# A change to a kernel

A Trainium2 kernel in Tile for eight cores. Each change is traced through the code before it is run; then its result is given, and at the end why.

## The inputs

From the reference program:

~~~python
kernel_name = 'mk_decoder_postln_d1_seqx_r4_565eb8'
~~~

The reference program's inputs, by name, type and shape, before any split over the cores:

~~~text
x: bfloat16 [8, 512, 256]
ctx_1024: bfloat16 [8, 512, 256]
L0_attn_Wq: bfloat16 [256, 256]
L0_attn_bq: bfloat16 [256]
L0_attn_Wk: bfloat16 [256, 64]
L0_attn_bk: bfloat16 [64]
L0_attn_Wv: bfloat16 [256, 64]
L0_attn_bv: bfloat16 [64]
L0_attn_Wo: bfloat16 [256, 256]
L0_attn_bo: bfloat16 [256]
L0_xattn_W_Q: bfloat16 [16, 256, 64]
L0_xattn_W_K: bfloat16 [16, 256, 64]
L0_xattn_W_V: bfloat16 [16, 256, 64]
L0_xattn_W_O: bfloat16 [16, 64, 256]
L0_xattn_b_Q: bfloat16 [16, 64]
L0_xattn_b_K: bfloat16 [16, 64]
L0_xattn_b_V: bfloat16 [16, 64]
L0_xattn_b_O: bfloat16 [256]
L0_ffn_gate_w: bfloat16 [256, 64]
L0_ffn_shared_gate_w: bfloat16 [256, 1]
L0_ffn_shared_gate_up_w: bfloat16 [256, 1024]
L0_ffn_shared_down_w: bfloat16 [512, 256]
L0_ffn_expert_gate_up_w: bfloat16 [64, 256, 256]
L0_ffn_expert_down_w: bfloat16 [64, 128, 256]
~~~

## The kernel

This version passes the check below.

~~~python
import numpy as np
import concourse.bass as bass
from concourse import mybir
BF = mybir.dt.bfloat16
F32 = mybir.dt.float32
I32 = mybir.dt.int32
AF = mybir.ActivationFunctionType
ALU = mybir.AluOpType
AX = mybir.AxisListType.X
GROUPS = [list(range(8))]
MAGIC = 12582912.0
_ALL = ("core_a", "core_b", "hbm")
DUMP = None
def input_shard_spec():
    return {
        "x": (_ALL, None, None),
        "ctx_1024": (_ALL, None, None),
        "L0_ffn_expert_gate_up_w": (_ALL, None, None),
        "L0_ffn_expert_down_w": (_ALL, None, None),
    }
def _constants():
    p = np.arange(128)
    ident = np.eye(128, dtype=np.float32)
    negge = -(p[:, None] >= p[None, :]).astype(np.float32)
    ones = np.ones((128, 128), np.float32)
    reset = np.ones((128, 8, 32), np.float32)
    reset[:, :, 0] = 0
    iolo = np.broadcast_to(np.arange(16)[:, None], (16, 8)).reshape(1, 128)
    iohi = np.broadcast_to(np.arange(8)[:, None], (8, 8)).reshape(1, 64)
    tval = np.broadcast_to(np.arange(32)[:, None], (32, 64)).reshape(1, 2048)
    dmask = (p[:, None] % 8 == np.arange(8)[None, :]).astype(np.float32)
    lomask = (p[:, None] // 8 == np.arange(16)[None, :]).astype(np.float32)
    e128 = np.broadcast_to((128 * np.arange(8))[:, None], (8, 32)).reshape(1, 256)
    own = 128 * np.arange(8)[None, :] + p[:, None] + 128
    pcol = p[:, None].astype(np.float32)
    parts = dict(ident=ident, negge=negge, ones=ones, dmask=dmask, lomask=lomask,
                 iolo=np.broadcast_to(iolo, (128, 128)), iohi=np.broadcast_to(iohi, (128, 64)),
                 tval=np.broadcast_to(tval, (128, 2048)))
    parts32 = dict(reset=reset.reshape(128, 256), e128=np.broadcast_to(e128, (128, 256)), own=own, pcol=pcol,
                   ident=ident)
    return parts, parts32
def kernel(tc, ins, outs):
    nc = tc.nc
    import ml_dtypes
    from contextlib import ExitStack
    V, S, G, T, SY = nc.vector, nc.scalar, nc.gpsimd, nc.tensor, nc.sync
    out = outs[0]
    I = lambda n: ins[n]
    with ExitStack() as es:
        cp = es.enter_context(tc.tile_pool(name="const", bufs=1))
        wk = es.enter_context(tc.tile_pool(name="work", bufs=2))
        att = ExitStack()
        apool = att.enter_context(tc.tile_pool(name="attn", bufs=1))
        cur = {"p": apool}
        keep = {"x2r", "x2b", "x2T", "gw", "sgu", "sdn", "egu", "edn", "zeros", "nhalf", "k16", "k32"}
        pp = att.enter_context(tc.tile_pool(name="probs", bufs=6))
        ps = es.enter_context(tc.tile_pool(name="ps_s", bufs=2, space=bass.MemoryType.PSUM))
        pa = es.enter_context(tc.tile_pool(name="ps_a", bufs=2, space=bass.MemoryType.PSUM))
        pfl = es.enter_context(tc.tile_pool(name="ps_f", bufs=1, space=bass.MemoryType.PSUM))
        pc = es.enter_context(tc.tile_pool(name="ps_c", bufs=1, space=bass.MemoryType.PSUM))
        class _Alternate:
            n = 0
            def tile(self, shape, dt, name):
                self.n += 1
                return (pfl, pc)[self.n % 2].tile(shape, dt, name=name)
        pm = _Alternate()
        dr = es.enter_context(tc.tile_pool(name="dram", bufs=1, space=bass.MemoryType.DRAM))
        def ct(name, shape, dt=BF):
            return (cp if name in keep else cur["p"]).tile(shape, dt, name=name)
        def load(name, shape, src, dt=BF, eng=None):
            t = ct(name, shape, dt)
            (eng or SY).dma_start(out=t[:], in_=src)
            return t
        def dump(name, ap):
            if DUMP is not None:
                DUMP(nc, name, ap)
        c16, c32 = _constants()
        n16 = sum(v.shape[1] for v in c16.values())
        n32 = sum(v.shape[1] for v in c32.values())
        cat16 = np.concatenate([np.asarray(v, np.float32) for v in c16.values()], 1).astype(ml_dtypes.bfloat16)
        cat32 = np.concatenate([np.asarray(v, np.float32) for v in c32.values()], 1).astype(np.float32)
        keep.update({"gw", "zeros"})
        d16 = nc.inline_tensor(cat16, name="cat16")
        d32 = nc.inline_tensor(cat32, name="cat32")
        k16 = ct("k16", [128, n16])
        k32 = ct("k32", [128, n32], F32)
        x_sb = load("x_sb", [128, 4, 256], I("x")[:, :, :].rearrange("o (i p) h -> p (o i) h", p=128))
        S.dma_start(out=k16[:, 0:128], in_=d16[:, 0:128])
        warm = ct("warm", [1, 1], F32)
        V.memset(warm[:], 0.0)
        S.activation(out=warm[:], in_=warm[:], func=AF.Exp)
        wq = load("wq", [128, 2, 256], I("L0_attn_Wq")[:, :].rearrange("(a p) n -> p a n", p=128))
        wkk = load("wkk", [128, 2, 64], I("L0_attn_Wk")[:, :].rearrange("(a p) n -> p a n", p=128), eng=S)
        wv = load("wv", [128, 2, 64], I("L0_attn_Wv")[:, :].rearrange("(a p) n -> p a n", p=128), eng=S)
        K16, o = {}, 0
        for k, v in c16.items():
            K16[k] = k16[:, o:o + v.shape[1]]
            o += v.shape[1]
        K32, o = {}, 0
        for k, v in c32.items():
            K32[k] = k32[:, o:o + v.shape[1]]
            o += v.shape[1]
        ident = K16["ident"]
        br = ct("br", [32, 128])
        G.memset(br[:], 0.0)
        G.dma_start(out=br[0:4, :].rearrange("g (h c) -> g h c", c=32)[:, :, 0:16],
                    in_=I("L0_attn_bq")[:].rearrange("(h g d) -> g h d", h=4, g=4))
        G.dma_start(out=br[4:5, :].rearrange("g (h c) -> g h c", c=32)[:, :, 0:16],
                    in_=I("L0_attn_bk")[:].rearrange("(g h d) -> g h d", g=1, h=4))
        br2 = ct("br2", [32, 128])
        G.memset(br2[:], 0.0)
        wqp = ct("wqp", [128, 2, 4, 4, 32])
        G.memset(wqp[:].bitcast(mybir.dt.uint32), 0)
        wkp = ct("wkp", [128, 2, 4, 32])
        G.memset(wkp[:].bitcast(mybir.dt.uint32), 0)
        bv = load("bv", [128, 64], I("L0_attn_bv")[:].partition_broadcast(128), eng=G)
        kTp = ct("kTp", [128, 4, 512])
        G.memset(kTp[:].bitcast(mybir.dt.uint32), 0)
        KT = ct("KT", [128, 16, 512])
        S.dma_start(out=br2[0:8, :], in_=I("L0_xattn_b_Q")[:, :].rearrange("(a b) e -> a (b e)", b=2))
        S.dma_start(out=br2[8:16, :], in_=I("L0_xattn_b_K")[:, :].rearrange("(a b) e -> a (b e)", b=2))
        c_sb = load("c_sb", [128, 4, 256], I("ctx_1024")[:, :, :].rearrange("o (i p) h -> p (o i) h", p=128))
        bo = load("bo", [128, 256], I("L0_attn_bo")[:].partition_broadcast(128), eng=G)
        WK = ct("WK", [128, 2, 16, 64])
        for a in range(2):
            SY.dma_start(out=WK[:, a], in_=I("L0_xattn_W_K")[:, a * 128:(a + 1) * 128, :].rearrange("h p e -> p h e"))
        wo = load("wo", [128, 2, 256], I("L0_attn_Wo")[:, :].rearrange("(a p) n -> p a n", p=128))
        WV = ct("WV", [128, 2, 16, 64])
        for a in range(2):
            SY.dma_start(out=WV[:, a], in_=I("L0_xattn_W_V")[:, a * 128:(a + 1) * 128, :].rearrange("h p e -> p h e"))
        bV = load("bV", [128, 1024], I("L0_xattn_b_V")[:, :].rearrange("h e -> (h e)").partition_broadcast(128), eng=G)
        WQ = ct("WQ", [128, 2, 16, 64])
        for a in range(2):
            SY.dma_start(out=WQ[:, a], in_=I("L0_xattn_W_Q")[:, a * 128:(a + 1) * 128, :].rearrange("h p e -> p h e"))
        for hf in range(2):
            G.memset(KT[64 - 64 * hf:128 - 64 * hf, :, :].rearrange("p (a b) k -> p a b k", b=2)[:, :, hf, :], 0.0)
        WO = load("WO", [128, 8, 256], I("L0_xattn_W_O")[:, :, :].rearrange("(a b) e d -> (b e) a d", b=2))
        bO = load("bO", [128, 256], I("L0_xattn_b_O")[:].partition_broadcast(128), eng=G)
        gw = ct("gw", [128, 2, 65])
        SY.dma_start(out=gw[:, :, 0:64], in_=I("L0_ffn_gate_w")[:, :].rearrange("(a p) n -> p a n", p=128))
        with nc.allow_non_contiguous_dma(reason="256 elements"):
            SY.dma_start(out=gw[:, :, 64:65], in_=I("L0_ffn_shared_gate_w")[:, :].rearrange("(a p) n -> p a n", p=128))
        sgu = load("sgu", [128, 2, 1024], I("L0_ffn_shared_gate_up_w")[:, :].rearrange("(a p) n -> p a n", p=128))
        sdn = load("sdn", [128, 4, 256], I("L0_ffn_shared_down_w")[:, :].rearrange("(a p) n -> p a n", p=128))
        SY.dma_start(out=k32[:], in_=d32[:, :])
        SY.dma_start(out=k16[:, 128:], in_=d16[:, 128:])
        egu = load("egu", [128, 8, 2, 256], I("L0_ffn_expert_gate_up_w")[:, :, :].rearrange("e (a p) n -> p e a n", p=128))
        edn = load("edn", [128, 8, 256], I("L0_ffn_expert_down_w")[:, :, :].rearrange("e p n -> p e n"))
        ydram = dr.tile([4096, 256], BF, name="ydram")
        xtab = dr.tile([4096, 256], BF, name="xtab")
        zeros = ct("zeros", [128, 2048])
        G.memset(zeros[:].bitcast(mybir.dt.uint32), 0)
        for j in range(4):
            SY.dma_start(out=ydram[:].rearrange("(j p r) h -> j p (r h)", j=4, p=128)[j], in_=zeros[:])
        nhalf = ct("nhalf", [128, 4], F32)
        V.memset(nhalf[:], -0.5)
        def layernorm(src, dsts, name):
            st = wk.tile([128, 6], F32, name=name + "_st")
            V.bn_stats(out=st[:], in_=src)
            mv = wk.tile([128, 2], F32, name=name + "_mv")
            V.bn_aggr(out=mv[:], in_=st[:])
            ve = wk.tile([128, 1], F32, name=name + "_ve")
            V.tensor_scalar(out=ve[:], in0=mv[:, 1:2], scalar1=1e-5, scalar2=None, op0=ALU.add)
            rs = wk.tile([128, 1], F32, name=name + "_rs")
            G.tensor_tensor(out=rs[:], in0=ve[:], in1=nhalf[:, 0:1], op=ALU.pow)
            for d in dsts:
                V.tensor_scalar(out=d, in0=src, scalar1=mv[:, 0:1], scalar2=rs[:], op0=ALU.subtract, op1=ALU.mult)
        xT = ct("xT", [128, 2, 512])
        cT = ct("cT", [128, 2, 512])
        bcols = ct("bcols", [128, 32], F32)
        bcol2 = ct("bcol2", [128, 32], F32)
        qT = ct("qT", [128, 4, 512])
        va = ct("va", [128, 4, 4, 17])
        V.memset(va[:, :, :, 16:17], 1.0)
        xb = ct("xb", [128, 4, 256], F32)
        x1r = ct("x1r", [128, 4, 256], F32)
        x1T = ct("x1T", [128, 2, 512])
        VA = ct("VA", [128, 4, 16, 65])
        V.memset(VA[:, :, :, 64:65], 1.0)
        QT = ct("QT", [128, 8, 512])
        Z2 = ct("Z2", [128, 4, 16, 64])
        x2r = ct("x2r", [128, 4, 256], F32)
        x2b = ct("x2b", [128, 4, 256])
        x2T = ct("x2T", [128, 2, 512])
        rl = ct("rl", [128, 2, 4, 16, 1], F32)
        def transpose_in(src, dst, a, pool, act=False):
            t = pool.tile([128, 512], BF, name="m")
            for i in range(4):
                T.transpose(t[:, i * 128:(i + 1) * 128], src[:, i, a * 128:(a + 1) * 128], ident)
            if act:
                S.activation(out=dst[:, a, :], in_=t[:], func=AF.Copy)
            else:
                V.tensor_copy(out=dst[:, a, :], in_=t[:])
        def bias2():
            t = pc.tile([128, 32], BF, name="m")
            T.transpose(t[:], br2[:], ident[0:32, 0:32])
            V.tensor_copy(out=bcol2[:], in_=t[:])
        def q1proj(g, hf, pool, act=False):
            t = pool.tile([128, 256], F32, name="m")
            for a in range(2):
                T.matmul(t[:], wqp[:, a, g, :, :], xT[:, a, hf * 256:(hf + 1) * 256], start=a == 0, stop=a == 1)
            o = qT[:, g, hf * 256:(hf + 1) * 256]
            if act:
                S.activation(out=o, in_=t[:], func=AF.Identity, bias=bcols[:, g:g + 1])
            else:
                V.tensor_scalar(out=o, in0=t[:], scalar1=bcols[:, g:g + 1], scalar2=None, op0=ALU.add)
        def v1proj():
            t = pc.tile([128, 4, 64], F32, name="m")
            for kb in range(4):
                for a in range(2):
                    T.matmul(t[:, kb, :], xT[:, a, kb * 128:(kb + 1) * 128], wv[:, a, :], start=a == 0, stop=a == 1)
            V.tensor_tensor(out=va[:, :, :, 0:16], in0=t[:].rearrange("p k (h d) -> p k h d", h=4),
                            in1=bv[:].rearrange("p (o h d) -> p o h d", o=1, h=4).to_broadcast([128, 4, 4, 16]), op=ALU.add)
        open_ = {}
        def kproj(hp, a, pool):
            if a == 0:
                open_["k", hp] = pool.tile([128, 512], F32, name="m")
            t = open_["k", hp]
            T.matmul(t[:], WK[:, a, 2 * hp:2 * hp + 2, :], cT[:, a, :], start=a == 0, stop=a == 1)
            if a == 1:
                kt = wk.tile([128, 512], BF, name="kt")
                V.tensor_scalar(out=kt[:], in0=t[:], scalar1=bcol2[:, 8 + hp:9 + hp], scalar2=None, op0=ALU.add)
                for h2 in range(2):
                    r = slice(64 * h2, 64 * h2 + 64)
                    G.tensor_copy(out=KT[r, 2 * hp + h2, :], in_=kt[r, :])
        def vproj(kb, hf, a, pool):
            if a == 0:
                open_["v", kb, hf] = pool.tile([128, 512], F32, name="m")
            t = open_["v", kb, hf]
            T.matmul(t[:], cT[:, a, kb * 128:(kb + 1) * 128], WV[:, a, 8 * hf:8 * hf + 8, :], start=a == 0, stop=a == 1)
            if a == 1:
                V.tensor_tensor(out=VA[:, kb, 8 * hf:8 * hf + 8, 0:64], in0=t[:].rearrange("p (h e) -> p h e", e=64),
                                in1=bV[:, hf * 512:(hf + 1) * 512].rearrange("p (h e) -> p h e", e=64), op=ALU.add)
        def qproj(q0, n, part, half, pool):
            m = 512 // n
            if half == 0:
                open_["q", q0, part] = pool.tile([128, m, n], F32, name="m")
            t = open_["q", q0, part]
            for j in range(half * m // 2, (half + 1) * m // 2):
                hp = part * m + j
                for a in range(2):
                    T.matmul(t[:, j, :], WQ[:, a, 2 * hp:2 * hp + 2, :], x1T[:, a, q0:q0 + n], start=a == 0, stop=a == 1)
            if half == 1:
                V.tensor_tensor(out=QT[:, part * m:part * m + m, q0:q0 + n], in0=t[:],
                                in1=bcol2[:, part * m:part * m + m].rearrange("p (j o) -> p j o", o=1).to_broadcast([128, m, n]), op=ALU.add)
        acc1 = {}
        class Step1:
            lag = 0
            def __init__(self, tiles, g, h0):
                self.tiles, self.g, self.h0 = tiles, g, h0
                self.nq, self.nh = 128 * len(tiles), 2 // len(tiles)
            def scores(self):
                q0 = self.tiles[0] * 128
                st = ps.tile([128, self.nh, 4, self.nq], F32, name="s")
                for h in range(self.nh):
                    for kb in range(4):
                        T.matmul(st[:, h, kb, :], kTp[:, self.h0 + h, kb * 128:(kb + 1) * 128], qT[:, self.g, q0:q0 + self.nq], start=True, stop=True)
                self.p = pp.tile([128, self.nh, 4, self.nq], BF, name="p")
                S.activation(out=self.p[:], in_=st[:], func=AF.Exp, scale=0.25)
            def values(self):
                if self.g == 0 and self.h0 == 0:
                    for i in self.tiles:
                        acc1[i] = pa.tile([128, 272], F32, name="acc")
                for h in range(self.nh):
                    c = (self.g * 4 + self.h0 + h) * 17
                    for n_, i in enumerate(self.tiles):
                        for kb in range(4):
                            T.matmul(acc1[i][:, c:c + 17], self.p[:, h, kb, n_ * 128:(n_ + 1) * 128], va[:, kb, self.h0 + h, :],
                                     start=kb == 0, stop=kb == 3)
        class Step2:
            lag = 1
            def __init__(self, tiles, hp):
                self.tiles, self.hp = tiles, hp
                self.base = tiles[0] * 128
                self.pieces, o = [], 0
                for kb in range(tiles[-1] + 1):
                    q0 = max(0, kb * 128 - self.base)
                    self.pieces.append((kb, q0, 128 * len(tiles) - q0, o))
                    o += 128 * len(tiles) - q0
                self.o = o
            def scores(self):
                st = ps.tile([128, 2, 512], F32, name="s")
                self.p = p = pp.tile([128, 2, 512], BF, name="p")
                for h2 in range(2):
                    for kb, q0, n, c in self.pieces:
                        T.matmul(st[:, h2, c:c + n], KT[:, 2 * self.hp + h2, kb * 128:(kb + 1) * 128],
                                 QT[:, self.hp, self.base + q0:self.base + q0 + n], start=True, stop=True)
                S.activation(out=p[:, :, 0:self.o], in_=st[:, :, 0:self.o], func=AF.Exp, scale=0.125)
                for kb, q0, n, c in self.pieces:
                    d = kb * 128 - self.base
                    if d >= 0:
                        b = c + d - q0
                        G.affine_select(out=p[:, :, b:b + 128], in_=p[:, :, b:b + 128], pattern=[[0, 2], [1, 128]],
                                        compare_op=ALU.is_ge, fill=0.0, base=0, channel_multiplier=-1)
            def values(self):
                nt = len(self.tiles)
                per = 2 // nt
                if self.hp % per == 0:
                    acc1["c"] = pa.tile([128, nt, 2 * per, 65], F32, name="acc")
                acc = acc1["c"]
                for h2 in range(2):
                    hl = (self.hp % per) * 2 + h2
                    for n_, i in enumerate(self.tiles):
                        for kb, q0, n, c in self.pieces[:i + 1]:
                            b = c + n_ * 128 - q0
                            T.matmul(acc[:, n_, hl, :], self.p[:, h2, b:b + 128], VA[:, kb, 2 * self.hp + h2, :], start=kb == 0, stop=kb == i)
                if self.hp % per == per - 1:
                    h0 = 2 * (self.hp - per + 1)
                    t0 = self.tiles[0]
                    r = rl[:, 1, t0:t0 + nt, h0:h0 + 2 * per, :]
                    V.reciprocal(out=r, in_=acc[:, :, :, 64:65])
                    V.tensor_tensor(out=Z2[:, t0:t0 + nt, h0:h0 + 2 * per, :], in0=acc[:, :, :, 0:64],
                                    in1=r.to_broadcast([128, nt, 2 * per, 64]), op=ALU.mult)
        tmp = {}
        def post1a(i):
            a3 = acc1[i][:].rearrange("p (h c) -> p h c", c=17)
            V.reciprocal(out=rl[:, 0, i], in_=a3[:, :, 16:17])
            z = wk.tile([128, 16, 16], BF, name="z1")
            V.tensor_tensor(out=z[:], in0=a3[:, :, 0:16], in1=rl[:, 0, i].to_broadcast([128, 16, 16]), op=ALU.mult)
            zf = z[:].rearrange("p h d -> p (h d)")
            t = pc.tile([128, 2, 128], BF, name="m")
            for a in range(2):
                T.transpose(t[:, a, :], zf[:, a * 128:(a + 1) * 128], ident)
            tmp["zT", i] = wk.tile([128, 2, 128], BF, name="zT1")
            V.tensor_copy(out=tmp["zT", i][:], in_=t[:])
        def post1b(i):
            o_ = pc.tile([128, 256], F32, name="m")
            for a in range(2):
                T.matmul(o_[:], tmp["zT", i][:, a, :], wo[:, a, :], start=a == 0, stop=a == 1)
            pre = wk.tile([128, 256], F32, name="pre")
            V.tensor_tensor(out=pre[:], in0=o_[:], in1=xb[:, i, :], op=ALU.add)
            tmp["x", i] = wk.tile([128, 256], BF, name="x1b")
            layernorm(pre[:], [tmp["x", i][:], x1r[:, i, :]], "ln1")
            G.tensor_tensor(out=x1r[:, i, :], in0=x1r[:, i, :], in1=bO[:], op=ALU.add)
        def post1c(i):
            t = pc.tile([128, 2, 128], BF, name="m")
            for a in range(2):
                T.transpose(t[:, a, :], tmp["x", i][:, a * 128:(a + 1) * 128], ident)
            V.tensor_copy(out=x1T[:, :, i * 128:(i + 1) * 128], in_=t[:])
        def post2a(i):
            zf = Z2[:, i, :, :].rearrange("p h e -> p (h e)")
            t = pc.tile([128, 8, 128], BF, name="m")
            for a in range(8):
                T.transpose(t[:, a, :], zf[:, a * 128:(a + 1) * 128], ident)
            tmp["zT", i] = wk.tile([128, 8, 128], BF, name="zT2")
            V.tensor_copy(out=tmp["zT", i][:], in_=t[:])
        def post2b(i):
            o_ = pc.tile([128, 256], F32, name="m")
            for a in range(8):
                T.matmul(o_[:], tmp["zT", i][:, a, :], WO[:, a, :], start=a == 0, stop=a == 7)
            pre = wk.tile([128, 256], F32, name="pre")
            V.tensor_tensor(out=pre[:], in0=o_[:], in1=x1r[:, i, :], op=ALU.add)
            layernorm(pre[:], [x2b[:, i, :], x2r[:, i, :]], "ln1")
        def post2c(i):
            t = pc.tile([128, 2, 128], BF, name="m")
            for a in range(2):
                T.transpose(t[:, a, :], x2b[:, i, a * 128:(a + 1) * 128], ident)
            V.tensor_copy(out=x2T[:, :, i * 128:(i + 1) * 128], in_=t[:])
        fill = {}
        def at(n, f, *a):
            fill.setdefault(n, []).append((f, a))
        at(0, q1proj, 1, 0, pc)
        at(1, q1proj, 2, 0, pfl)
        at(2, q1proj, 3, 0, pc)
        at(2, transpose_in, c_sb, cT, 0, pfl)
        at(3, transpose_in, c_sb, cT, 1, pc)
        at(3, bias2)
        for g in range(4):
            at(5 + 2 * g, q1proj, g, 1, pc)
        def halves(n, f, *a):
            at(n, f, *a, 0, pfl)
            at(n + 1, f, *a, 1, pfl)
        for i in range(6):
            halves(4 + 2 * i, kproj, i)
        halves(16, vproj, 0, 0)
        halves(18, vproj, 1, 0)
        for i in range(6, 8):
            halves(20 + 2 * i - 12, kproj, i)
        for i in range(4):
            halves(24 + 2 * i, qproj, 0, 256, i)
        halves(32, vproj, 0, 1)
        halves(34, vproj, 1, 1)
        halves(36, qproj, 256, 128, 0)
        halves(38, qproj, 256, 128, 1)
        halves(40, vproj, 2, 0)
        halves(42, qproj, 384, 128, 0)
        halves(44, vproj, 2, 1)
        halves(46, qproj, 384, 128, 1)
        halves(48, vproj, 3, 0)
        halves(50, vproj, 3, 1)
        for i, (a_, b_, c_) in enumerate(((16, 18, 21), (17, 19, 22), (24, 26, 29), (32, 34, 37))):
            at(a_, post1a, i)
            at(b_, post1b, i)
            at(c_, post1c, i)
        for i, (a_, b_, c_) in enumerate(((43, 44, 47), (45, 46, 49), (51, 52, 55))):
            at(a_, post2a, i)
            at(b_, post2b, i)
            at(c_, post2c, i)
        steps = [Step1([0, 1], g, h) for g in range(4) for h in range(4)]
        steps += [Step1([i], g, h) for i in (2, 3) for g in range(4) for h in (0, 2)]
        steps += [Step2(tl, hp) for tl in ([0, 1], [2], [3]) for hp in range(8)]
        with tc.manual_schedule(engines={mybir.EngineType.PE}):
            for a in range(2):
                V.tensor_copy(out=wqp[:, a, :, :, 0:16], in_=wq[:, a, :].rearrange("p (h g d) -> p g h d", h=4, g=4))
            V.tensor_copy(out=wkp[:, :, :, 0:16], in_=wkk[:].rearrange("p a (h d) -> p a h d", h=4))
            t = pa.tile([128, 32], BF, name="acc")
            transpose_in(x_sb, xT, 0, pfl)
            transpose_in(x_sb, xT, 1, pc, True)
            T.transpose(t[:], br[:], ident[0:32, 0:32])
            V.tensor_copy(out=bcols[:], in_=t[:])
            tk = pa.tile([128, 512], F32, name="acc")
            for a in range(2):
                T.matmul(tk[:], wkp[:, a, :, :], xT[:, a, :], start=a == 0, stop=a == 1)
            def kpad(h):
                r = slice(32 * h, 32 * h + 32)
                V.tensor_scalar(out=kTp[r, h, :], in0=tk[r, :], scalar1=bcols[r, 4:5], scalar2=None, op0=ALU.add)
            kpad(0)
            q1proj(0, 0, pfl, True)
            for h in range(1, 4):
                kpad(h)
            steps[0].scores()
            v1proj()
            steps[1].scores()
            for i in range(4):
                G.tensor_tensor(out=xb[:, i, :], in0=x_sb[:, i, :], in1=bo[:], op=ALU.add)
            late = []
            for n, s_ in enumerate(steps):
                if n + 2 < len(steps):
                    steps[n + 2].scores()
                if s_.lag:
                    late.append(s_)
                    if len(late) > 2:
                        late.pop(0).values()
                else:
                    s_.values()
                for f, a in fill.get(n, ()):
                    f(*a)
            for s_ in late:
                s_.values()
            post2a(3)
            post2b(3)
            post2c(3)
        dump("x2", x2r[:])
        att.close()
        cur["p"] = es.enter_context(tc.tile_pool(name="moe", bufs=1, reuse_waits="tile"))
        lg = pa.tile([128, 4, 65], F32, name="acc")
        for i in range(4):
            for a in range(2):
                T.matmul(lg[:, i, :], x2T[:, a, i * 128:(i + 1) * 128], gw[:, a, :], start=a == 0, stop=a == 1)
        m8 = ct("m8", [128, 4, 8], F32)
        for i in range(4):
            V.max(out=m8[:, i, :], in_=lg[:, i, 0:64])
        lm = ct("lm", [128, 4, 64], F32)
        V.tensor_tensor(out=lm[:], in0=lg[:, :, 0:64], in1=m8[:, :, 0:1].to_broadcast([128, 4, 64]), op=ALU.subtract)
        ex = ct("ex", [128, 4, 64], F32)
        S.activation(out=ex[:], in_=lm[:], func=AF.Exp)
        mk = ct("mk", [128, 4, 64], F32)
        V.tensor_tensor(out=mk[:], in0=lg[:, :, 0:64], in1=m8[:, :, 7:8].to_broadcast([128, 4, 64]), op=ALU.is_ge)
        V.tensor_tensor(out=ex[:], in0=ex[:], in1=mk[:], op=ALU.mult)
        sm = ct("sm", [128, 4, 1], F32)
        V.tensor_reduce(out=sm[:], in_=ex[:], axis=AX, op=ALU.add)
        V.reciprocal(out=sm[:], in_=sm[:])
        V.tensor_tensor(out=ex[:], in0=ex[:], in1=sm[:].to_broadcast([128, 4, 64]), op=ALU.mult)
        wen = ct("wen", [128, 4, 64], F32)
        V.scalar_tensor_tensor(out=wen[:], in0=mk[:], scalar=-1.0, in1=ex[:], op0=ALU.add, op1=ALU.add)
        sgl = ct("sgl", [128, 4, 1], F32)
        V.tensor_copy(out=sgl[:], in_=lg[:, :, 64:65])
        wT = ct("wT", [64, 512], F32)
        t = pm.tile([64, 512], F32, name="m")
        for i in range(4):
            T.transpose(t[:, i * 128:(i + 1) * 128], wen[:, i, :], K32["ident"])
        V.tensor_copy(out=wT[:], in_=t[:])
        wr = ct("wr", [8, 8, 512], F32)
        with tc.collective(replica_groups=GROUPS, shared_outs=[wr[:], xtab[:]], sems=2) as cc:
            n1 = cc.remote_dma_broadcast_einops(wr[:], wT[:], remote_sem=cc.sems[0], rearrange="R (S e) t -> S e R t")
            n2 = cc.remote_dma_broadcast_einops(xtab[:].rearrange("(r p i) h -> r p (i h)", r=8, p=128),
                                                x2b[:].rearrange("p i h -> p (i h)"), remote_sem=cc.sems[1], repeat="R p f -> S R p f")
            cc.wait_inc(cc.sems[0], n1, acquire=[wr[:]])
            cc.wait_inc(cc.sems[1], n2, acquire=[xtab[:]])
        act_s = ct("act_s", [128, 4, 512])
        for f in range(4):
            st = ps.tile([128, 2, 512], F32, name="s")
            for u in range(2):
                for a in range(2):
                    T.matmul(st[:, u, :], sgu[:, a, u * 512 + f * 128:u * 512 + (f + 1) * 128], x2T[:, a, :], start=a == 0, stop=a == 1)
            sg = wk.tile([128, 512], F32, name="sg")
            S.activation(out=sg[:], in_=st[:, 0, :], func=AF.Silu)
            V.tensor_tensor(out=act_s[:, f, :], in0=st[:, 1, :], in1=sg[:], op=ALU.mult)
        sgs = ct("sgs", [128, 4, 1], F32)
        S.activation(out=sgs[:], in_=sgl[:], func=AF.Sigmoid)
        base = ct("base", [128, 4, 256], F32)
        for i in range(4):
            t = pm.tile([128, 256], F32, name="m")
            for f in range(4):
                T.matmul(t[:], act_s[:, f, i * 128:(i + 1) * 128], sdn[:, f, :], start=f == 0, stop=f == 3)
            V.scalar_tensor_tensor(out=base[:, i, :], in0=t[:], scalar=sgs[:, i, :], in1=x2r[:, i, :], op0=ALU.mult, op1=ALU.add)
        dump("base", base[:])
        wt = pa.tile([128, 32, 8], F32, name="acc")
        for q in range(32):
            T.transpose(wt[:, q, :], wr[:, q // 4, (q % 4) * 128:(q % 4 + 1) * 128], K32["ident"][0:8, 0:8])
        wb = ct("wb", [128, 32, 8])
        V.tensor_copy(out=wb[:], in_=wt[:])
        mask = ct("mask", [128, 8, 32])
        V.tensor_scalar(out=mask[:], in0=wt[:].rearrange("p q e -> p e q"), scalar1=0.0, scalar2=None, op0=ALU.is_ge)
        mflat = mask[:].rearrange("p e q -> p (e q)")
        cu = pm.tile([128, 2, 256], F32, name="m")
        T.matmul(cu[:, 0, :], K16["ones"], mflat, start=True, stop=True)
        T.matmul(cu[:, 1, :], K16["negge"], mflat, start=True, stop=True)
        sc = ct("sc", [128, 256], F32)
        V.tensor_tensor_scan(out=sc[:], data0=K32["reset"], data1=cu[:, 0, :], initial=0.0, op0=ALU.mult, op1=ALU.add)
        pos = ct("pos", [128, 8, 32], F32)
        pf = pos[:].rearrange("p e q -> p (e q)")
        V.tensor_tensor(out=pf, in0=cu[:, 1, :], in1=sc[:], op=ALU.add)
        V.scalar_tensor_tensor(out=pf, in0=mflat, scalar=-4096.0, in1=pf, op0=ALU.mult, op1=ALU.add)
        V.tensor_scalar(out=pf, in0=pf, scalar1=4096.0, scalar2=None, op0=ALU.add)
        hi = ct("hi", [128, 8, 32], F32)
        hf_ = hi[:].rearrange("p e q -> p (e q)")
        V.tensor_scalar(out=hf_, in0=pf, scalar1=-7.5, scalar2=0.0625, op0=ALU.add, op1=ALU.mult)
        hb = ct("hb", [128, 32, 8])
        V.tensor_scalar(out=hf_, in0=hf_, scalar1=MAGIC, scalar2=MAGIC, op0=ALU.add, op1=ALU.subtract)
        V.tensor_copy(out=hb[:], in_=hi[:].rearrange("p e q -> p q e"))
        lob = ct("lob", [128, 32, 8])
        V.scalar_tensor_tensor(out=lob[:], in0=hi[:].rearrange("p e q -> p q e"), scalar=-16.0,
                               in1=pos[:].rearrange("p e q -> p q e"), op0=ALU.mult, op1=ALU.add)
        key = ct("key", [128, 8, 32], F32)
        kf = key[:].rearrange("p e q -> p (e q)")
        V.tensor_scalar(out=kf, in0=pf, scalar1=128.0, scalar2=8192.0, op0=ALU.is_ge, op1=ALU.mult)
        V.tensor_tensor(out=kf, in0=kf, in1=pf, op=ALU.add)
        V.tensor_tensor(out=kf, in0=kf, in1=K32["e128"], op=ALU.add)
        L = ct("L", [128, 32], F32)
        V.tensor_reduce(out=L[:], in_=key[:].rearrange("p e q -> p q e"), axis=AX, op=ALU.min)
        eh = ct("eh", [128, 32], F32)
        V.tensor_scalar(out=eh[:], in0=L[:], scalar1=-63.5, scalar2=1.0 / 128, op0=ALU.add, op1=ALU.mult)
        V.tensor_scalar(out=eh[:], in0=eh[:], scalar1=MAGIC, scalar2=MAGIC, op0=ALU.add, op1=ALU.subtract)
        chh = ct("chh", [128, 32], F32)
        V.scalar_tensor_tensor(out=chh[:], in0=eh[:], scalar=-128.0, in1=L[:], op0=ALU.mult, op1=ALU.add)
        hv = ct("hv", [128, 2, 32, 8])
        V.tensor_scalar(out=hv[:, 0, :, :], in0=eh[:].rearrange("p (q o) -> p q o", o=1).to_broadcast([128, 32, 8]),
                        scalar1=1.0, scalar2=None, op0=ALU.add)
        V.tensor_copy(out=hv[:, 1, :, :], in_=chh[:].rearrange("p (q o) -> p q o", o=1).to_broadcast([128, 32, 8]))
        ohl = ct("ohl", [128, 32, 16, 8])
        V.tensor_tensor(out=ohl[:], in0=lob[:].rearrange("p q (o e) -> p q o e", o=1).to_broadcast([128, 32, 16, 8]),
                        in1=K16["iolo"].rearrange("p (o l e) -> p o l e", o=1, l=16).to_broadcast([128, 32, 16, 8]), op=ALU.is_equal)
        oh = ct("oh", [128, 32, 8, 8])
        V.tensor_tensor(out=oh[:], in0=hb[:].rearrange("p q (o e) -> p q o e", o=1).to_broadcast([128, 32, 8, 8]),
                        in1=K16["iohi"].rearrange("p (o l e) -> p o l e", o=1, l=8).to_broadcast([128, 32, 8, 8]), op=ALU.is_equal)
        rhs = ct("rhs", [128, 5, 32, 64])
        of = oh[:].rearrange("p q l e -> p (q l e)")
        S.activation(out=rhs[:, 0].rearrange("p q f -> p (q f)"), in_=of, func=AF.Copy, scale=K32["pcol"])
        V.tensor_tensor(out=rhs[:, 1].rearrange("p q f -> p (q f)"), in0=of, in1=K16["tval"], op=ALU.mult)
        for v, src in ((2, wb[:]), (3, hv[:, 0]), (4, hv[:, 1])):
            V.tensor_tensor(out=rhs[:, v].rearrange("p q (l e) -> p q l e", l=8), in0=oh[:],
                            in1=src.rearrange("p q (o e) -> p q o e", o=1).to_broadcast([128, 32, 8, 8]), op=ALU.mult)
        ix = pm.tile([128, 5, 8, 8], F32, name="m")
        for q in range(32):
            T.matmul(ix[:].rearrange("p v l e -> p v (l e)"), ohl[:, q], rhs[:, :, q, :], start=q == 0, stop=q == 31)
        dm = ct("dm", [128, 40, 8], F32)
        V.tensor_tensor(out=dm[:], in0=ix[:].rearrange("p v l e -> p (v l) e"),
                        in1=K16["dmask"].rearrange("p (o e) -> p o e", o=1).to_broadcast([128, 40, 8]), op=ALU.mult)
        red = ct("red", [128, 40, 1], F32)
        V.tensor_reduce(out=red[:], in_=dm[:], axis=AX, op=ALU.add)
        lh2 = ct("lh2", [128, 40, 16])
        V.tensor_tensor(out=lh2[:], in0=red[:].to_broadcast([128, 40, 16]),
                        in1=K16["lomask"].rearrange("p (o l) -> p o l", o=1).to_broadcast([128, 40, 16]), op=ALU.mult)
        mt = pm.tile([128, 5, 8], F32, name="m")
        for v in range(5):
            T.matmul(mt[:, v, :], lh2[:, v * 8:(v + 1) * 8, :], K16["dmask"], start=True, stop=True)
        meta = ct("meta", [128, 5, 8], F32)
        V.tensor_copy(out=meta[:], in_=mt[:])
        dump("meta", meta[:])
        rr = ct("rr", [128, 8], F32)
        V.tensor_scalar(out=rr[:], in0=meta[:, 1, :], scalar1=-1.5, scalar2=0.25, op0=ALU.add, op1=ALU.mult)
        V.tensor_scalar(out=rr[:], in0=rr[:], scalar1=MAGIC, scalar2=MAGIC, op0=ALU.add, op1=ALU.subtract)
        V.scalar_tensor_tensor(out=rr[:], in0=rr[:], scalar=508.0, in1=meta[:, 1, :], op0=ALU.mult, op1=ALU.add)
        V.scalar_tensor_tensor(out=rr[:], in0=meta[:, 0, :], scalar=4.0, in1=rr[:], op0=ALU.mult, op1=ALU.add)
        rowi = ct("rowi", [128, 8], I32)
        V.tensor_copy(out=rowi[:], in_=rr[:])
        hc = ct("hc", [128, 8], F32)
        V.scalar_tensor_tensor(out=hc[:], in0=meta[:, 3, :], scalar=128.0, in1=meta[:, 4, :], op0=ALU.mult, op1=ALU.add)
        ish = ct("ish", [128, 8], F32)
        V.tensor_tensor(out=ish[:], in0=hc[:], in1=K32["own"], op=ALU.is_equal)
        V.scalar_tensor_tensor(out=ish[:], in0=ish[:], scalar=-65536.0, in1=rr[:], op0=ALU.mult, op1=ALU.add)
        V.tensor_scalar(out=ish[:], in0=ish[:], scalar1=65536.0, scalar2=None, op0=ALU.add)
        scat = ct("scat", [128, 8], I32)
        V.tensor_copy(out=scat[:], in_=ish[:])
        dump("rowi", rowi[:])
        dump("scat", scat[:])
        io = ct("io", [128, 1024], mybir.dt.int16)
        G.iota(io[:], pattern=[[1, 1024]], base=128, channel_multiplier=0, allow_small_or_imprecise_dtypes=True)
        cmb = ct("cmb", [128, 8, 1024])
        xs = ct("xs", [128, 8, 256])
        xsT = ct("xsT", [128, 8, 2, 128])
        oe = ct("oe", [128, 8, 256])
        for e in range(8):
            G.indirect_dma_start(out=xs[:, e, :], out_offset=None, in_=xtab[:],
                                 in_offset=bass.IndirectOffsetOnAxis(ap=rowi[:, e:e + 1], axis=0))
        for e in range(8):
            V.tensor_scalar(out=cmb[:, e, 0:128 * (e + 1)], in0=io[:, 0:128 * (e + 1)], scalar1=hc[:, e:e + 1], scalar2=meta[:, 2, e:e + 1],
                            op0=ALU.is_equal, op1=ALU.mult)
        for eg in range(2):
            gps = ps.tile([128, 2, 4, 128], F32, name="s")
            for e4 in range(4):
                e = eg * 4 + e4
                t = pm.tile([128, 2, 128], BF, name="m")
                for a in range(2):
                    T.transpose(t[:, a, :], xs[:, e, a * 128:(a + 1) * 128], ident)
                V.tensor_copy(out=xsT[:, e], in_=t[:])
                for u in range(2):
                    for a in range(2):
                        T.matmul(gps[:, u, e4, :], egu[:, e, a, u * 128:(u + 1) * 128], xsT[:, e, a, :], start=a == 0, stop=a == 1)
            sg = wk.tile([128, 512], F32, name="sg")
            S.activation(out=sg[:], in_=gps[:, 0].rearrange("p e c -> p (e c)"), func=AF.Silu)
            ac = wk.tile([128, 4, 128], BF, name="ac")
            V.tensor_tensor(out=ac[:].rearrange("p e c -> p (e c)"), in0=gps[:, 1].rearrange("p e c -> p (e c)"), in1=sg[:], op=ALU.mult)
            for e4 in range(4):
                e = eg * 4 + e4
                t = pm.tile([128, 256], F32, name="m")
                T.matmul(t[:], ac[:, e4, :], edn[:, e, :], start=True, stop=True)
                S.activation(out=oe[:, e, :], in_=t[:], func=AF.Copy)
        yh = ct("yh", [128, 8, 256])
        scs = []
        for h in range(7, -1, -1):
            t = pa.tile([128, 256], F32, name="acc")
            for e in range(h, 8):
                T.matmul(t[:], cmb[:, e, h * 128:(h + 1) * 128], oe[:, e, :], start=e == h, stop=e == 7)
            V.tensor_copy(out=yh[:, h, :], in_=t[:])
            sc_ = G.indirect_dma_start(out=ydram[:], out_offset=bass.IndirectOffsetOnAxis(ap=scat[:, h:h + 1], axis=0),
                                       in_=yh[:, h, :], in_offset=None, bounds_check=4095, oob_is_err=False)
            for q in scs:
                tc.declare_no_dep(sc_.ins, q.ins, reason="rows are disjoint")
            scs.append(sc_)
        ya = ct("ya", [128, 8, 2, 2, 256])
        yin = ydram[:].rearrange("(s p i) h -> (s p) (i h)", s=8, p=128)
        with tc.collective(replica_groups=GROUPS, shared_outs=[ya[:]], sems=2) as cc:
            ns = []
            for j in range(2):
                ns.append(cc.remote_dma_broadcast_einops(ya[:, :, j].rearrange("p r i h -> p r (i h)"), yin[:, j * 512:(j + 1) * 512],
                                                         remote_sem=cc.sems[j], rearrange="R (S p) f -> S p R f"))
                for q in scs:
                    tc.add_manual_dep(cc.last_trigger.ins, q.ins.name,
                                      mybir.DependencyInfo(mybir.DependencyClass.Sync, mybir.DependencyReason.DATA), reason="scattered rows")
            for j in range(2):
                cc.wait_inc(cc.sems[j], ns[j], acquire=[ya[:, :, j]])
        fin = ct("fin", [128, 2, 2, 256])
        fall = ct("fall", [128, 8, 2, 2, 256])
        fsem = []
        for j in range(2):
            t = pa.tile([128, 512], F32, name="acc")
            for r in range(8):
                T.matmul(t[:], ident, ya[:, r, j].rearrange("p i h -> p (i h)"), start=r == 0, stop=r == 7)
            bj = base[:, 2 * j:2 * j + 2, :]
            V.tensor_tensor(out=bj, in0=t[:].rearrange("p (i h) -> p i h", i=2), in1=bj, op=ALU.add)
            st = wk.tile([128, 2, 6], F32, name="l3s")
            mv = wk.tile([128, 2, 2], F32, name="l3m")
            for i in range(2):
                V.bn_stats(out=st[:, i], in_=bj[:, i, :])
                V.bn_aggr(out=mv[:, i], in_=st[:, i])
            ve = wk.tile([128, 2, 1], F32, name="l3v")
            V.tensor_scalar(out=ve[:], in0=mv[:, :, 1:2], scalar1=1e-5, scalar2=None, op0=ALU.add)
            rs = wk.tile([128, 2, 1], F32, name="l3r")
            G.tensor_tensor(out=rs[:], in0=ve[:], in1=nhalf[:, 0:2].rearrange("p (i o) -> p i o", o=1), op=ALU.pow)
            for i in range(2):
                V.tensor_scalar(out=fin[:, j, i], in0=bj[:, i, :], scalar1=mv[:, i, 0:1], scalar2=rs[:, i], op0=ALU.subtract, op1=ALU.mult)
        with tc.collective(replica_groups=GROUPS, shared_outs=[fall[:]], sems=2) as cc:
            ns = []
            for j in range(2):
                ns.append(cc.remote_dma_broadcast_einops(fall[:, :, j].rearrange("p r i h -> p r (i h)"), fin[:, j].rearrange("p i h -> p (i h)"),
                                                         remote_sem=cc.sems[j], repeat="R p f -> S p R f"))
            for j in range(2):
                cc.wait_inc(cc.sems[j], ns[j], acquire=[fall[:, :, j]])
        for j in range(2):
            for r in range(8):
                (SY if r % 2 else S).dma_start(out=out[r].rearrange("(j i p) h -> j p i h", p=128, i=2)[j], in_=fall[:, r, j])
~~~

## The check

Each version is built for the chip and then run in the instruction-level simulator with its race detector on. The run must end, and the outputs must be finite and agree with the reference within bounds. A version can fail by a data race, a semaphore race, a deadlock, NaN or inf, wrong values, a read of memory that it has not written, or a refusal by the build. The simulator fills memory that was never written with NaN and refuses most reads of bytes that still belong to an earlier tile. Tile gives a tile its slot at its first write; tiles of one tag take their slots in the order in which the code first writes them, while other ready work may be reordered; a deadlock over slots is found when the kernel is built. The race detector takes semaphore waits and drains, with what follows from them, as order. Queue order serves between TensorE's matmuls and transposes, except in the row-tile case below; on another engine it does not order a compute instruction's write after an earlier compute instruction's read, whatever the distance. It also counts as data races, when nothing orders them, two engines on one PSUM bank and 32-partition quadrant, reads included; two matmuls from different row tiles of one tiling mode into one bank and quadrant; and two Pool instructions in which different Q7 cores both read or both write the same 16 partitions, the cores being counted from each operand's start partition. A wait on an engine's compute instruction covers its earlier compute instructions. Most reads of SBUF or PSUM bytes last written under another tensor's name are refused, padding included.

## Change 1, to the kernel above

~~~diff
--- before.py
+++ after.py
@@ -56,14 +56,7 @@
         pp = att.enter_context(tc.tile_pool(name="probs", bufs=6))
         ps = es.enter_context(tc.tile_pool(name="ps_s", bufs=2, space=bass.MemoryType.PSUM))
         pa = es.enter_context(tc.tile_pool(name="ps_a", bufs=2, space=bass.MemoryType.PSUM))
-        pfl = es.enter_context(tc.tile_pool(name="ps_f", bufs=1, space=bass.MemoryType.PSUM))
-        pc = es.enter_context(tc.tile_pool(name="ps_c", bufs=1, space=bass.MemoryType.PSUM))
-        class _Alternate:
-            n = 0
-            def tile(self, shape, dt, name):
-                self.n += 1
-                return (pfl, pc)[self.n % 2].tile(shape, dt, name=name)
-        pm = _Alternate()
+        pm = es.enter_context(tc.tile_pool(name="ps_m", bufs=2, space=bass.MemoryType.PSUM))
         dr = es.enter_context(tc.tile_pool(name="dram", bufs=1, space=bass.MemoryType.DRAM))
         def ct(name, shape, dt=BF):
             return (cp if name in keep else cur["p"]).tile(shape, dt, name=name)
@@ -192,7 +185,7 @@
             else:
                 V.tensor_copy(out=dst[:, a, :], in_=t[:])
         def bias2():
-            t = pc.tile([128, 32], BF, name="m")
+            t = pm.tile([128, 32], BF, name="m")
             T.transpose(t[:], br2[:], ident[0:32, 0:32])
             V.tensor_copy(out=bcol2[:], in_=t[:])
         def q1proj(g, hf, pool, act=False):
@@ -205,7 +198,7 @@
             else:
                 V.tensor_scalar(out=o, in0=t[:], scalar1=bcols[:, g:g + 1], scalar2=None, op0=ALU.add)
         def v1proj():
-            t = pc.tile([128, 4, 64], F32, name="m")
+            t = pm.tile([128, 4, 64], F32, name="m")
             for kb in range(4):
                 for a in range(2):
                     T.matmul(t[:, kb, :], xT[:, a, kb * 128:(kb + 1) * 128], wv[:, a, :], start=a == 0, stop=a == 1)
@@ -318,13 +311,13 @@
             z = wk.tile([128, 16, 16], BF, name="z1")
             V.tensor_tensor(out=z[:], in0=a3[:, :, 0:16], in1=rl[:, 0, i].to_broadcast([128, 16, 16]), op=ALU.mult)
             zf = z[:].rearrange("p h d -> p (h d)")
-            t = pc.tile([128, 2, 128], BF, name="m")
+            t = pm.tile([128, 2, 128], BF, name="m")
             for a in range(2):
                 T.transpose(t[:, a, :], zf[:, a * 128:(a + 1) * 128], ident)
             tmp["zT", i] = wk.tile([128, 2, 128], BF, name="zT1")
             V.tensor_copy(out=tmp["zT", i][:], in_=t[:])
         def post1b(i):
-            o_ = pc.tile([128, 256], F32, name="m")
+            o_ = pm.tile([128, 256], F32, name="m")
             for a in range(2):
                 T.matmul(o_[:], tmp["zT", i][:, a, :], wo[:, a, :], start=a == 0, stop=a == 1)
             pre = wk.tile([128, 256], F32, name="pre")
@@ -333,43 +326,43 @@
             layernorm(pre[:], [tmp["x", i][:], x1r[:, i, :]], "ln1")
             G.tensor_tensor(out=x1r[:, i, :], in0=x1r[:, i, :], in1=bO[:], op=ALU.add)
         def post1c(i):
-            t = pc.tile([128, 2, 128], BF, name="m")
+            t = pm.tile([128, 2, 128], BF, name="m")
             for a in range(2):
                 T.transpose(t[:, a, :], tmp["x", i][:, a * 128:(a + 1) * 128], ident)
             V.tensor_copy(out=x1T[:, :, i * 128:(i + 1) * 128], in_=t[:])
         def post2a(i):
             zf = Z2[:, i, :, :].rearrange("p h e -> p (h e)")
-            t = pc.tile([128, 8, 128], BF, name="m")
+            t = pm.tile([128, 8, 128], BF, name="m")
             for a in range(8):
                 T.transpose(t[:, a, :], zf[:, a * 128:(a + 1) * 128], ident)
             tmp["zT", i] = wk.tile([128, 8, 128], BF, name="zT2")
             V.tensor_copy(out=tmp["zT", i][:], in_=t[:])
         def post2b(i):
-            o_ = pc.tile([128, 256], F32, name="m")
+            o_ = pm.tile([128, 256], F32, name="m")
             for a in range(8):
                 T.matmul(o_[:], tmp["zT", i][:, a, :], WO[:, a, :], start=a == 0, stop=a == 7)
             pre = wk.tile([128, 256], F32, name="pre")
             V.tensor_tensor(out=pre[:], in0=o_[:], in1=x1r[:, i, :], op=ALU.add)
             layernorm(pre[:], [x2b[:, i, :], x2r[:, i, :]], "ln1")
         def post2c(i):
-            t = pc.tile([128, 2, 128], BF, name="m")
+            t = pm.tile([128, 2, 128], BF, name="m")
             for a in range(2):
                 T.transpose(t[:, a, :], x2b[:, i, a * 128:(a + 1) * 128], ident)
             V.tensor_copy(out=x2T[:, :, i * 128:(i + 1) * 128], in_=t[:])
         fill = {}
         def at(n, f, *a):
             fill.setdefault(n, []).append((f, a))
-        at(0, q1proj, 1, 0, pc)
-        at(1, q1proj, 2, 0, pfl)
-        at(2, q1proj, 3, 0, pc)
-        at(2, transpose_in, c_sb, cT, 0, pfl)
-        at(3, transpose_in, c_sb, cT, 1, pc)
+        at(0, q1proj, 1, 0, pm)
+        at(1, q1proj, 2, 0, pm)
+        at(2, q1proj, 3, 0, pm)
+        at(2, transpose_in, c_sb, cT, 0, pm)
+        at(3, transpose_in, c_sb, cT, 1, pm)
         at(3, bias2)
         for g in range(4):
-            at(5 + 2 * g, q1proj, g, 1, pc)
+            at(5 + 2 * g, q1proj, g, 1, pm)
         def halves(n, f, *a):
-            at(n, f, *a, 0, pfl)
-            at(n + 1, f, *a, 1, pfl)
+            at(n, f, *a, 0, pm)
+            at(n + 1, f, *a, 1, pm)
         for i in range(6):
             halves(4 + 2 * i, kproj, i)
         halves(16, vproj, 0, 0)
@@ -378,12 +371,12 @@
             halves(20 + 2 * i - 12, kproj, i)
         for i in range(4):
             halves(24 + 2 * i, qproj, 0, 256, i)
-        halves(32, vproj, 0, 1)
-        halves(34, vproj, 1, 1)
-        halves(36, qproj, 256, 128, 0)
+        halves(32, qproj, 256, 128, 0)
+        halves(34, vproj, 0, 1)
+        halves(36, vproj, 1, 1)
         halves(38, qproj, 256, 128, 1)
-        halves(40, vproj, 2, 0)
-        halves(42, qproj, 384, 128, 0)
+        halves(40, qproj, 384, 128, 0)
+        halves(42, vproj, 2, 0)
         halves(44, vproj, 2, 1)
         halves(46, qproj, 384, 128, 1)
         halves(48, vproj, 3, 0)
@@ -404,8 +397,8 @@
                 V.tensor_copy(out=wqp[:, a, :, :, 0:16], in_=wq[:, a, :].rearrange("p (h g d) -> p g h d", h=4, g=4))
             V.tensor_copy(out=wkp[:, :, :, 0:16], in_=wkk[:].rearrange("p a (h d) -> p a h d", h=4))
             t = pa.tile([128, 32], BF, name="acc")
-            transpose_in(x_sb, xT, 0, pfl)
-            transpose_in(x_sb, xT, 1, pc, True)
+            transpose_in(x_sb, xT, 0, pm)
+            transpose_in(x_sb, xT, 1, pm, True)
             T.transpose(t[:], br[:], ident[0:32, 0:32])
             V.tensor_copy(out=bcols[:], in_=t[:])
             tk = pa.tile([128, 512], F32, name="acc")
@@ -415,7 +408,7 @@
                 r = slice(32 * h, 32 * h + 32)
                 V.tensor_scalar(out=kTp[r, h, :], in0=tk[r, :], scalar1=bcols[r, 4:5], scalar2=None, op0=ALU.add)
             kpad(0)
-            q1proj(0, 0, pfl, True)
+            q1proj(0, 0, pm, True)
             for h in range(1, 4):
                 kpad(h)
             steps[0].scores()
~~~

### Trace

**Step 1. The hunks.**
- Pools: `pfl` and `pc` (one buffer each) and `_Alternate` give way to `pm`, pool `ps_m`, `bufs=2`, tag "m".
- `bias2`, `v1proj`, `post1a` to `post1c`, `post2a` to `post2c`: their PSUM tile now comes from `pm`.
- `at(...)` and `halves(...)`: `pm` is passed as the pool for `q1proj`, `transpose_in`, `kproj`, `vproj` and `qproj`.
- Fill order: `qproj 256 part 0` moves from 36 to 32, `vproj 0,1` from 32 to 34, `vproj 1,1` from 34 to 36, `qproj 384 part 0` from 42 to 40, `vproj 2,0` from 40 to 42.
- Prologue: both `transpose_in(x_sb, ...)` calls and `q1proj(0, 0, ...)` use `pm`.

**Step 2. Does PSUM still fit?** `ps` holds [128, 2, 512] F32, 4096 bytes per partition, two banks, times two buffers: 4 banks. `pa` holds 2, and `pm` holds 2. The largest "m" tile is 2 KiB: [128, 512] F32, or `post2a`'s [128, 8, 128] BF at 8·128·2 = 2048 bytes. The total is 8 banks, which equals the count the Trainium skill gives. The total before was 4+2+1+1, also 8.

**Step 3. Can a half-open tile starve the shared tag?** A `halves` tile is first written at fill n and evacuated at n+1, while PE follows the code order. Two other "m" tiles falling between the halves could demand the open slot if slots turn strictly in rotation. Each fill list runs in the order of the `at` calls, with q1proj first, then the halves, then the post calls.
- Fill 4: kproj 0 half 0. Fill 5: q1proj(0,1), then kproj 0 half 1. One tile lies between.
- Fill 16: vproj(0,0) half 0, then post1a(0). Fill 17: half 1, then post1a(1). One lies between.
- Fill 24: qproj half 0, post1a(2). Fill 25: half 1. One.
- Fill 32: qproj(256,0) half 0, post1a(3). Fill 33: half 1. One.
- Fill 44: vproj(2,1) half 0, post2b(0). Fill 45: half 1, then post2a(1). One.
- Fill 46: qproj(384,1) half 0, post2b(1). Fill 47: half 1, then post2c(0). One.
- Fills 50 and 51: none between.

With at most one tile between, that tile takes the other slot, and the following "m" tile comes only after the open one has been given its evacuation. Neither a rotating nor a free-list slot choice closes a cycle here.

**Step 4. Where do the steps sit?** `Step1([0, 1], g, h)` gives 16 steps, 0 to 15. The second list gives 2·4·2 = 16, steps 16 to 31. Step2 gives 8 per tile list: 32 to 39 for [0,1], 40 to 47 for [2], 48 to 55 for [3].

At trip n the code issues `steps[n + 2].scores()`, then a delayed `values()`, then `for f, a in fill.get(n, ()): f(*a)`. With `if len(late) > 2: late.pop(0).values()`:
- n=32: late = [32]. n=33: [32, 33].
- n=34: [32, 33, 34], and 32 is popped.
- In general, trip n runs the values of step n−2, before fill n.

**Step 5. Are the moved qproj calls in time?**
- `qproj(256, 128, 0)` at 32 and 33 reads `x1T` columns 256 to 383. `post1c(2)` wrote them at fill 29. Its QT pairs 0 to 3 are first read by step 40's scores at n=38, after 33.
- `qproj(256, 128, 1)` is unmoved at 38 and 39. Pair 4 belongs to step 44, whose scores run at n=42.
- `qproj(384, 128, 0)` at 40 and 41 reads `x1T` columns 384 to 511. These come from `post1c(3)` at fill 37. Step 48's scores run at n=46.

All producers precede their readers.

**Step 6. Are vproj(0,1) and vproj(1,1) in time?** They write `VA[:, kb, 8:16, 0:64]` in half 1, now at fills 35 and 37. The first reader of heads 8 and up is hp=4, step 36, whose values run at n=38. Fill 37 precedes trip 38, so the move leaves one trip of room.

**Step 7. Is vproj(2,0) in time?** Its half 1 makes the only write of `VA[:, 2, 0:8, 0:64]`:
`V.tensor_tensor(out=VA[:, kb, 8 * hf:8 * hf + 8, 0:64], ...)`. It moved from fill 41 to fill 43.

The reader is step 40, `Step2([2], 0)`. Its values run at n=42: after the append, late = [40, 41, 42] and 40 is popped. With i=2, `self.pieces[:i + 1]` holds kb = 0, 1, 2. The matmul for kb=2 takes `VA[:, kb, 2 * self.hp + h2, :]`, that is `VA[:, 2, 0, :]` and `VA[:, 2, 1, :]`, all 65 columns.

At that point fill 41 has run, but it now contains `qproj(384,128,0)` half 1. vproj(2,0) half 0 comes in fill 42, after these values, and the write comes in fill 43. At n=43 the values of step 41 (hp=1, heads 2 and 3) again precede fill 43. By n=44 heads 4 and 5 are written. Four heads of key block 2 are thus read before any write.

Before the change, half 1 was at fill 41, ahead of trip 42.

**Step 8. Did anything else write those bytes?** The only other write of `VA` is `V.memset(VA[:, :, :, 64:65], 1.0)`, which covers column 64 only. `VA` is a `bufs=1` tile of the `attn` pool with its own name, so no earlier tile of that tag leaves data.

Could dependency tracking put the later write first? It follows code order: the read comes first, so the later V write becomes a write-after-read behind the matmul. No schedule brings the data forward, and PE is under `manual_schedule` in code order besides.

**Step 9. What follows from the read?** Columns 0 to 63 hold never-written bytes, which the simulator fills with NaN. They enter the accumulation in `acc`, then Z2 for tile 2, heads 0 to 3, and would spread through `post2b` to x2. Thus NaN would also appear downstream, but the cause met first is the operand read itself.

**Step 10. The rest.** `vproj(2,1)` at 44 and 45 serves step 44 (hp=4) at n=46, in time. `vproj(3,0)` at 48 and 49 serves step 48 at n=50, in time. After the block, `pm.tile(...)` in the MoE part turns over two banks as the alternation did.

**Step 11. Weighing.** The pool merge raises no space or slot fault on this trace. The reordered fills contain one certain fault on every schedule: the kb=2 matmuls of steps 40 and 41 read `VA[:, 2, 0:4, 0:64]` before `vproj(2, 0)` writes it. The forecast is a failure by a read of never-written memory, with NaN downstream as the second possible label.

Verdict before the run: it reads memory that it has not written, or goes out of bounds (chance of passing: 3 in 100).

### Result

The version read memory that it had not written, or went out of bounds.

~~~text
concourse.bass_interp.WorkerFailure: Worker process crashed during simulation: 1 (exit code 1), 2 (exit code 1), 3 (exit code 1), 4 (exit code 1), 5 (exit code 1), 6 (exit code 1), 7 (exit code 1), 8 (exit code 1)
Worker 1 raised RuntimeError: Attempt to read data for sbuf tensor VA_204 (id: 45) accessed memory that's partially uninitialized
(The other workers' errors are in this exception's `raised`, and on stderr.)
~~~

## Trying a fix

Step 7 already found this fault. The message's `VA_204` is the tile `VA`. Its uninitialized part is `VA[:, 2, 0:4, 0:64]`, read in trips 42 and 43 because `halves(42, vproj, 2, 0)` writes in fill 43. The write must return to fill 41.

~~~diff
--- before.py
+++ after.py
@@ -376,6 +376,6 @@
         halves(36, vproj, 1, 1)
         halves(38, qproj, 256, 128, 1)
-        halves(40, qproj, 384, 128, 0)
-        halves(42, vproj, 2, 0)
+        halves(40, vproj, 2, 0)
+        halves(42, qproj, 384, 128, 0)
         halves(44, vproj, 2, 1)
         halves(46, qproj, 384, 128, 1)
~~~

Key block 2, heads 0 to 7, is now written in fill 41, before trip 42 reads it. The exchanged `qproj` ends in fill 43: its `x1T` columns come from fill 37 and step 48's scores run at trip 46. The moves at 32, 34 and 36 meet their readers. PSUM stays at eight banks, and no pair of halves encloses more than one other `m` tile. The remaining risk is an unseen fault of the merged pool, which looks small. Chance of passing: 93 in 100.

The patched version passed the check.

The run confirms that fill 41 comes in time and that the merged pool and the other three moves pass; no chip run was made. The patch cures the fault and gives up only the exchange at 40 and 42. "The write must return to fill 41" is too strong: fill 40 would also precede trip 42. "Its uninitialized part is `VA[:, 2, 0:4, 0:64]`" covers both trips' reads; the first refused read is head 0.

## Why change 1 failed

The deciding rule comes from the message and the check: a matmul's operand bytes must be written before they are read. Tile takes the order of accesses that touch the same bytes from the code, so it cannot bring a later write forward. Before the change `halves(40, vproj, 2, 0)` protected the same matmul.

By the code a chip would be harmed as well: the matmul multiplies leftover SBUF bytes, and the later write cannot mend the sum (not run).

The trace in hindsight. The forecast was right, and step 7 decided it.

Step 8 says "The only other write of `VA` is `V.memset(VA[:, :, :, 64:65], 1.0)`". In fact `vproj` is called for four kb and two hf, so seven other `vproj` outputs also write `VA`. None covers kb=2, heads 0 to 7, columns 0 to 63, so the finding stands.

Step 6 says "the move leaves one trip of room". There is no spare trip: a write in fill 38 would come after the values of trip 38, which read it. Its finding that fill 37 is in time stands.

The result settles that the operand read stops the run; the NaN of step 9 was never reached. The build went through, and the patched version passed with the pool still merged, which bears out steps 2 and 3 on space and slots. Its pass also bears out steps 5 and 6 on the moves at 32, 34 and 36.

To carry over. When fills are reordered in a hand-scheduled loop, write down for each moved producer the trip of its last half and the trip of its first reader, counting whether the reader runs before the fill within a trip.
